# A change to a kernel

A Trainium2 kernel in raw Bass. Each change is traced through the code before it is run; then its result is given, and at the end why.

## The inputs

From the reference program:

~~~python
kernel_name = 'mk_hybrid_d1_jaxref_r8_c2da5f'
~~~

The reference program's inputs, by name, type and shape:

~~~text
L0_attn_a_x: float32 [16, 512, 128]
L0_attn_a_ln0_w: float32 [128]
L0_attn_a_ln0_b: float32 [128]
L0_attn_a_ln1_w: float32 [4, 128]
L0_attn_a_ln1_b: float32 [4, 128]
L0_attn_a_ln2_w: float32 [4, 128]
L0_attn_a_ln2_b: float32 [4, 128]
L0_attn_a_time_decay: float32 [4, 128]
L0_attn_a_time_first: float32 [4, 128]
L0_attn_a_tmk: float32 [4, 128]
L0_attn_a_tmv: float32 [4, 128]
L0_attn_a_tmr: float32 [4, 128]
L0_attn_a_Wk: float32 [4, 128, 128]
L0_attn_a_Wv: float32 [4, 128, 128]
L0_attn_a_Wr: float32 [4, 128, 128]
L0_attn_a_Wo: float32 [4, 128, 128]
L0_attn_a_cmk: float32 [4, 128]
L0_attn_a_cmr: float32 [4, 128]
L0_attn_a_Wck: float32 [4, 512, 128]
L0_attn_a_Wcv: float32 [4, 128, 512]
L0_attn_a_Wcr: float32 [4, 128, 128]
L0_attn_b_w_qkv: float32 [192, 128]
L0_attn_b_w_out: float32 [128, 64]
L0_attn_b_b_out: float32 [128]
L0_ffn_w_gate: float32 [352, 128]
L0_ffn_w_up: float32 [352, 128]
L0_ffn_w_down: float32 [128, 352]
~~~

## The kernel

This version passes the check below. Parts that the changes do not touch are left out, as marked.

~~~python
from contextlib import ExitStack
import concourse.bass as bass
from concourse import mybir
F32 = mybir.dt.float32
U32 = mybir.dt.uint32
I32 = mybir.dt.int32
ALU = mybir.AluOpType
ACT = mybir.ActivationFunctionType
AX = mybir.AxisListType.X
L, NB, T, C, F, I, D = 4, 16, 512, 128, 512, 352, 64
NT = T // 128
NR = L * NB
EPS = 1e-5
# ... lines 14 to 16 left out
STEP, FLOOR = 2.0 ** 22, 1.25 * 2.0 ** 22
# ... lines 18 to 24 stand in the diff
KC = [(0, 128), (128, 128), (256, 96)]
Q_AT = 58
FFN_AT = NR + 5
LN2_LAG = 6
EARLY = 10
ATT_AT, FFN2_AT = FFN_AT + 16, FFN_AT + 25
TICKS = FFN2_AT + 35
class Waits:
    def __init__(self, engine):
        self.engine, self.seen = engine, {}
    def wait_ge(self, semaphore, value):
        if value > self.seen.get(semaphore, 0):
            self.seen[semaphore] = value
            self.engine.wait_ge(semaphore, value)
class Steps:
    def __init__(self, semaphore):
        self.semaphore, self.n = semaphore, 0
    def next(self):
        self.n += 1
        return self.semaphore, 1
    def so_far(self):
        return self.semaphore, self.n
class Bank:
    def __init__(self, ap):
        self.ap, self.until = ap, (None, 0)
    def hand_over(self, semaphore, value):
        before, self.until = self.until, (semaphore, value)
        return before
def hybrid_program(nc, x_in, weights, vecs, rows, fp4w, qkv, wout, mask, ident, out):
    ctx = ExitStack()
    with ctx:
        def sb(name, shape, dt=F32):
            return ctx.enter_context(nc.sbuf_tensor(name, shape, dt))
        def ring(name, n, shape):
            return [sb(f"{name}{k}", shape) for k in range(n)]
# ... lines 60 to 81 stand in the diff
        WU = sb("WU", [128, I])
        WD = sb("WD", [128, 3, 128])
        wqkv = sb("wqkv", [64, 3, 128])
        AW = sb("AW", [128, 2, 128])
        wo_s = sb("wo_s", [64, 128])
        msk = sb("msk", [128, 128])
        idn = sb("idn", [128, 128])
        mhalf = sb("mhalf", [128, 2 * NT])
        ps = ctx.enter_context(nc.psum_tensor("ps", [128, 8, 512], F32))
        bank = [Bank(ps[:, k, :]) for k in range(8)]
# ... lines 92 to 99 stand in the diff
        dh1, dh2 = ring("dh1", 2, [128, T]), ring("dh2", 2, [128, T])
        xt, xk, xc, cr = [ring(k, 2, [128, T]) for k in ("xt", "xk", "xc", "cr")]
        kf = ring("kf", 3, [128, 4, T])
        big = sb("big", [128, 4, T])
        Wl = [W[:, l, :] for l in range(L)]
        hh = [Wl[k][:, 0:NT * I] for k in range(3)]
        qw, qm, qt = Wl[0][:, 0:NQ], Wl[1][:, 0:NQ], Wl[2][:, 0:NQ]
        hq = [[Wl[3][:, k * T:(k + 1) * T] for k in range(3)], [ed[0][:, 0, :], ed[0][:, 1, :], ed[1][:, 0, :]]]
# ... lines 108 to 116 stand in the diff
        iz = xi
        xsc = ring("xsc", 2, [128, 2, 32])
# ... lines 119 to 143 stand in the diff
        q_steps, q_y, q_xq, q_turned, wg_done, wu_done, wd_done = [sem(k) for k in (
            "q_steps", "q_y", "q_xq", "q_turned", "wg", "wu", "wd")]
        aw_mm, aw_done = sem("aw_mm"), sem("aw")
        f_res, fx_am, fx_s, fx_ri, fx_y, fx_m, fx_t, fx_q, fx_xq, f_turned, fx_done = [sem(k) for k in (
            "f_res", "fx_am", "fx_s", "fx_ri", "fx_y", "fx_m", "fx_t", "fx_q", "fx_xq", "f_turned", "fx")]
        g_mm, u_mm, silu_done, hu_done, fh_am, fh_s, fh_ri = [sem(k) for k in (
# ... lines 150 to 155 left out
        sim_mm, msk_done, amax_done, ap_done, ari_done, p_turned, pt_done, pv_mm, a_x = [sem(k) for k in (
            "sim_mm", "msk", "amax", "ap", "ari", "p_turned", "pt", "pv_mm", "a_x")]
        chunk = lambda a, j: a[:, j * 128:(j + 1) * 128]
        by_tok = lambda a: a[:, :].rearrange("p (j c) -> p j c", j=NT)
        to_toks = lambda k: row[:, k:k + 1, :].to_broadcast([128, NT, 128])
# ... lines 161 to 180 stand in the diff
                    last = e.bn_stats(g.of(g.st, n)[:, 2 * k:2 * k + 2, :].rearrange("p a s -> p (a s)"),
                                      src[:, k * 256:(k + 1) * 256].rearrange("p (a c) -> p c a", a=2))
# ... lines 183 to 205 stand in the diff
                return e.tensor_reduce(am, values, AX, ALU.max, apply_absolute_value=True)
            def block_scale(s, am):
                return e.tensor_scalar(s, am, SIXTH_UP, LEAST_UP, ALU.mult, ALU.max)
# ... lines 209 to 229 left out
            def init_stats(b):
                if 0 <= b < NB:
                    w.wait_ge(x_here[b if b < 4 else 3 + b // 4], 16 if b < 4 else 64)
                    stats(n_in, b, X[b])
            def init_affine(b):
# ... lines 235 to 262 stand in the diff
                    e.tensor_tensor_scan(pp[r % 2][:, 1:T + 1], col(wneg, r).to_broadcast([128, T]), pK[:, :], -1e38,
                                         ALU.add, ALU.max).then_inc(pp_done, 1)
            def sub_d(r):
                if 0 <= r < NR:
                    w.wait_ge(args_done, r - 1)
# ... lines 268 to 278 stand in the diff
                    w.wait_ge(v_mm, r + 1)
                    w.wait_ge(p_done, r - 1)
                    e.tensor_tensor(rv[r % 2][:, :], er[r % 2][:, :], pV[:, :], ALU.mult).then_inc(rv_done, 1)
# ... lines 282 to 307 left out
            def gated(r):
                if 0 <= r < NR:
# ... lines 310 to 312 left out
                    e.scalar_tensor_tensor(out=p[r % 2][:, :], in0=pV[:, :], scalar=1.0, in1=rv[r % 2][:, :],
                                           op0=ALU.add, op1=ALU.mult).then_inc(p_done, 1)
            def rwkv(r):
                if 0 <= r < NR:
# ... lines 317 to 326 stand in the diff
                    stats(n_2, r, X[r % NB])
            def mix_k(r):
                if 0 <= r < NR:
                    w.wait_ge(kf_mm[3], r - 1)
                    w.wait_ge(dh2_done, r + 1)
# ... lines 332 to 427 left out
            def a_add(n):
                if n in range(NB):
# ... lines 430 to 432 left out
                    for j in range(NT):
                        last = e.scalar_tensor_tensor(
                            out=chunk(X[n], j), in0=chunk(pKV, j), scalar=sm[n % 2][:, 0, j:j + 1], in1=chunk(X[n], j),
                            op0=ALU.mult, op1=ALU.add)
                    last.then_inc(a_x, 1)
            prepare_vectors()
            for t in range(TICKS):
                fh_sub(ffn_job(t - 7), 1)
# ... lines 441 to 447 stand in the diff
                bn1(t - 2)
# ... lines 449 to 456 left out
                gated(t - 6)
# ... lines 458 to 473 stand in the diff
                fx_scale(ffn_job(t - 2))
                mul_up(ffn_job(t - 5), 3)
# ... lines 476 to 487 stand in the diff
                mul_s1(t - 5)
                fh_inverse(ffn_job(t - 5))
                a_mask(att_job(t - 5), 0)
        def gpsimd():
            e = nc.gpsimd
            w, own = Waits(e), Steps(sem("gpsimd_steps"))
# ... lines 494 to 498 left out
            def roots(rs, st, done, scale=1.0, eps=EPS):
                k = st.shape[1]
                w.wait_ge(consts, PADS)
                e.tensor_scalar(rs[:, 2, :], st[:, :, 2], scale / 128.0, eps, ALU.mult, ALU.add).then_inc(*own.next())
                e.tensor_scalar(rs[:, 1, :], st[:, :, 1], -1.0, None, ALU.mult)
                w.wait_ge(*own.so_far())
                e.tensor_tensor(rs[:, 0, :], rs[:, 2, :], mhalf[:, 0:k], ALU.pow).then_inc(*own.next())
                w.wait_ge(*own.so_far())
                e.tensor_tensor(rs[:, 1, :], rs[:, 1, :], rs[:, 0, :], ALU.mult).then_inc(done, 1)
# ... lines 508 to 514 left out
            def weights_divided(u):
                if u == 0:
                    w.wait_ge(q_steps, 3)
                    e.tensor_tensor(blocks(qw), blocks(qw), spread(wsc[:, 0, :], NQ // 16), ALU.mult).then_inc(q_y, 1)
            def weights_scaled(u):
# ... lines 520 to 539 stand in the diff
                    w.wait_ge(bb_done, r + 1)
                    e.tensor_tensor(er[r % 2][:, :], er[r % 2][:, :], bb[r % 2][:, 0:T], ALU.add).then_inc(den_done, 1)
# ... lines 542 to 601 left out
            for t in range(TICKS):
# ... lines 603 to 614 left out
                fh_scaled(ffn_job(t - 9), 1)
# ... lines 616 to 622 stand in the diff
                weights_scaled(t - Q_AT - 5)
        def scalar():
            e = nc.scalar
            w = Waits(e)
            def normalise(g, n, src, dst):
                rs = g.of(g.rs, n)
                w.wait_ge(g.nr, n + g.lag + 1)
                for j in range(NT):
                    last = e.activation(chunk(dst, j), chunk(src, j), ACT.Identity, bias=rs[:, 1, j:j + 1],
                                        scale=rs[:, 0, j:j + 1])
                last.then_inc(g.z, 1)
# ... lines 634 to 636 left out
            def weights_kept():
                for n, (dst, scale, done) in enumerate(((WG, 1.0, wg_done), (WU, 1.0, wu_done))):
                    w.wait_ge(q_turned, n + 1)
                    e.activation(dst[:, :], pT[:, 0:I], ACT.Copy, scale=scale).then_inc(done, 1)
                w.wait_ge(q_turned, 3)
                for n, (o, k) in enumerate(KC):
                    last = e.activation(WD[0:k, n, :], pT[0:k, o:o + 128], ACT.Copy)
                last.then_inc(wd_done, 1)
# ... lines 645 to 672 stand in the diff
                    w.wait_ge(*lent_V[r])
                    w.wait_ge(r_mm, r + 1)
# ... lines 675 to 681 stand in the diff
                    e.activation(ed[r % 2][:, 0, :], dd[r % 2][:, :], ACT.Relu, bias=col(ew, r))
                    e.activation(ed[r % 2][:, 1, :], dd[r % 2][:, :], ACT.Relu, bias=col(wneg, r), scale=-1.0).then_inc(args_done, 1)
            def exp_d(r):
                if 0 <= r < NR:
                    w.wait_ge(*lent_T[r])
                    w.wait_ge(args_done, r + 1)
                    e.activation(pT[:, :], ed[r % 2][:, 0, :], ACT.Exp, scale=-1.0).then_inc(ed_done, 1)
            def exp_k(r):
                if 0 <= r < NR:
                    w.wait_ge(args_done, r + 1)
                    e.activation(ed[r % 2][:, 1, :], ed[r % 2][:, 1, :], ACT.Exp, scale=-1.0).then_inc(ek_done, 1)
# ... lines 693 to 699 stand in the diff
                    w.wait_ge(den_done, r + 1)
                    e.activation(rc[r % 2][:, :], er[r % 2][:, :].bitcast(I32), ACT.Exp, bias=SEED,
                                 scale=-LN2 / 2.0 ** 23).then_inc(seed_done, 1)
            def square_1(r):
                if 0 <= r < NR:
# ... lines 705 to 714 stand in the diff
                    w.wait_ge(xc_done, r - 1)
                    w.wait_ge(turned2, r + 1)
                    e.activation(h2[r % 2][:, 1:T + 1], pT[:, :], ACT.Identity, bias=v_of(r, LN2B),
                                 scale=v_of(r, LN2W)).then_inc(h2_done, 1)
# ... lines 719 to 729 left out
            def tanh_c(r):
                if 0 <= r < NR:
                    w.wait_ge(x_done, r - 1)
                    w.wait_ge(cr_mm, r + 1)
                    e.activation(cr[r % 2][:, :], pR[:, :], ACT.Tanh, scale=0.5).then_inc(cr_done, 1)
# ... lines 735 to 743 stand in the diff
                if n in range(2 * NB):
                    w.wait_ge(argr_done, NR)
                    w.wait_ge(args_done, NR)
                    w.wait_ge(u_mm, NT * n - NT)
# ... lines 748 to 808 left out
            def a_exp(n, i):
                if n in range(NB):
                    size, s = (i + 1) * 128, sm[n % 2]
# ... lines 812 to 816 left out
            def keep_pt(n, j):
                if n in range(NB):
                    w.wait_ge(pv_mm, n - 1)
                    w.wait_ge(p_turned, NT * n + j + 1)
# ... lines 821 to 835 stand in the diff
                relu(t - 11, 2)
# ... lines 837 to 839 left out
                keep_pt(att_job(t - 7), 1)
# ... lines 841 to 847 stand in the diff
                keep_ag(att_job(t - 5))
# ... lines 849 to 851 left out
                keep_ax(att_job(t - 4))
# ... lines 853 to 859 stand in the diff
                init_z(t - 1)
# ... lines 861 to 869 left out
        def tensor():
# ... lines 871 to 876 left out
            def weights_turned():
# ... lines 878 to 884 left out
                for o, k in KC:
                    last = e.transpose(pT[0:k, o:o + 128], qw[:, Q_D + o:Q_D + o + k], idn[:, :])
                last.then_inc(q_turned, 1)
            def folded():
                w.wait_ge(att_here, 48)
                w.wait_ge(*bT.hand_over(aw_done, 1))
                e.matmul(pT[:, 0:128], wqkv[:, 0, :], wqkv[:, 1, :], start=True, stop=True)
                e.matmul(pT[:, 128:256], wqkv[:, 2, :], wo_s[:, :], start=True, stop=True).then_inc(aw_mm, 1)
            def weights_in(u):
                if u == 0:
                    weights_turned()
                    folded()
            def turn1(r):
                if 0 <= r < NR:
                    w.wait_ge(small_here, 48)
                    w.wait_ge(*bT.hand_over(h1_done, r + 1))
                    w.wait_ge(n_1.z, r + 1)
                    turn(pT, z1[r % 2], turned1)
            def keys(r):
                if 0 <= r < NR:
                    w.wait_ge(*bK.hand_over(d_done, r + 1))
                    w.wait_ge(w_here[r // NB], 16)
# ... lines 907 to 932 stand in the diff
            def lend_T(r):
                if 0 <= r < NR:
                    lent_T[r] = bT.hand_over(aa_done, r + 1)
            def lend_V(r):
                if 0 <= r < NR:
                    lent_V[r] = bV.hand_over(p_done, r + 1)
# ... lines 939 to 950 stand in the diff
                    w.wait_ge(*bT.hand_over(h2_done, r + 1))
                    w.wait_ge(n_2.z, r + 1)
                    turn(pT, z2[r % 2], turned2)
# ... lines 954 to 958 left out
            def ff_gate(r):
                if 0 <= r < NR:
                    w.wait_ge(*bR.hand_over(cr_done, r + 1))
                    w.wait_ge(xc_done, r + 1)
                    for j in range(NT):
                        last = e.matmul(chunk(pR, j), chunk(xc[r % 2], j), w_of(r, WCR), start=True, stop=True)
                    last.then_inc(cr_mm, 1)
            def ff_values(r, half):
                if 0 <= r < NR:
# ... lines 968 to 973 stand in the diff
                                            start=f == 0 and j == 0, stop=f == 3, skip_group_check=True)
                    if half:
                        last.then_inc(kv_mm, 1)
# ... lines 977 to 1049 left out
            def p_turn(n, j):
                if n in range(NB):
                    w.wait_ge(*bY[j].hand_over(pt_done, NT * n + j + 1))
                    w.wait_ge(ap_done, NT * n + NT)
                    for i in range(j, NT):
                        last = e.transpose(chunk(pY[j], i), P[n % 2][:, i, j * 128:(j + 1) * 128], idn[:, :])
                    last.then_inc(p_turned, 1)
            def p_values(n):
                if n in range(NB):
                    w.wait_ge(*bKV.hand_over(a_x, n + 1))
                    w.wait_ge(av_done, n + 1)
                    w.wait_ge(pt_done, NT * n + NT)
                    for i in range(NT):
                        for j in range(i + 1):
                            last = e.matmul(chunk(pKV, i), PT[n % 2][:, j, i * 128:(i + 1) * 128], chunk(av[n % 3], j),
                                            start=j == 0, stop=j == i)
                    last.then_inc(pv_mm, 1)
            for t in range(TICKS):
                lend_T(t - 7)
                f_gate(ffn_job(t - 6), 1)
                keys(t - 6)
# ... lines 1071 to 1096 left out
                a_keys(att_job(t - 5))
# ... lines 1098 to 1103 stand in the diff
                ff_values(t - 12, 1)
# ... lines 1105 to 1113 left out
        def sync():
            e = nc.sync
            w = Waits(e)
            for b in range(NB):
# ... lines 1118 to 1121 left out
                if b % 4 == 1:
                    e.dma_start(W[:, b // 4, :], weights[:, b // 4, :]).then_inc(w_here[b // 4], 16)
            for d, s in ((wqkv[:, :, :], qkv), (wo_s[:, :], wout), (msk[:, :], mask)):
                e.dma_start(d, s).then_inc(att_here, 16)
            w.wait_ge(kv_mm, NB)
# ... lines 1127 to 1133 stand in the diff
                w.wait_ge(f_x, NB + n + 1)
                e.dma_start(out[n].rearrange("(j p) c -> p j c", p=128), by_tok(X[n])).then_inc(stored, 16)
# ... lines 1136 to 1150 left out
    vecs = np.stack([a(n) for n in ("ln1_w", "ln1_b", "ln2_w", "ln2_b", "time_decay", "time_first", "tmk", "tmv",
                                    "tmr", "cmk", "cmr")]).transpose(2, 0, 1)
    rows = np.stack([np.broadcast_to(v, (128, 128)) for v in (a("ln0_w"), a("ln0_b"), g["L0_attn_b_b_out"])], axis=1)
# ... lines 1154 to 1171 left out
~~~

## The check

Each version is built for the chip and then run in the instruction-level simulator with its race detector on. The run must end, and the outputs must be finite and agree with the reference within bounds. A version can fail by a data race, a semaphore race, a deadlock, NaN or inf, wrong values, a read of memory that it has not written, or a refusal by the build. The simulator fills memory that was never written with NaN and refuses most reads of bytes that still belong to an earlier tile.

## Change 1, to the kernel above

~~~diff
--- before.py
+++ after.py
@@ -18,7 +18,9 @@
 LN2 = 0.6931471805599453
 SEED = LN2 * (127.0 - 0.04367744889921346)
 CUBIC, LEAD = 0.9991106956842978, 1.000889996847986
-CAP = 30.0
+CAP, BIG = 30.0, 3.0e38
+ROOT_SEED = LN2 * 63.5 - 0.18117945103602753
+ROOT_B, ROOT_C, ROOT_R = 1.2010822484555626, 1.4256689734683168, 1.8119322349731568
 WK, WV, WR, WO, WCK, WCR, WCV, NW = 0, 1, 2, 3, 4, 8, 9, 13
 LN1W, LN1B, LN2W, LN2B, TD, TF, TMK, TMV, TMR, CMK, CMR, NV = range(12)
 Q_G, Q_U, Q_D, NQ = 0, 384, 768, 1120
@@ -60,22 +62,22 @@
         def sem(name):
             return ctx.enter_context(nc.semaphore("s_" + name))
         class Norm:
-            def __init__(self, name, size, lag=0, beside=None):
+            def __init__(self, name, size, lag=0, beside=None, rows=3):
                 self.size, self.lag = size, lag
                 self.stats, self.z = sem(name + "_stats"), sem(name + "_z")
                 if beside:
                     self.nr, self.st2, self.rs2, at = beside.nr, beside.st2, beside.rs2, NT
                 else:
                     self.nr, at = sem(name + "_nr"), 0
-                    self.st2, self.rs2 = ring(name + "_st", size, [128, 2 * NT, 3]), ring(name + "_rs", size, [128, 3, 2 * NT])
+                    self.st2, self.rs2 = ring(name + "_st", size, [128, 2 * NT, 3]), ring(name + "_rs", size, [128, rows, 2 * NT])
                 self.st, self.rs = [k[:, at:at + NT, :] for k in self.st2], [k[:, :, at:at + NT] for k in self.rs2]
                 self.of = lambda r, n: r[(n + lag) % size]
         X = [sb(f"X{b}", [128, T]) for b in range(NB)]
         W = sb("W", [128, L, NW * 128])
-        W2 = sb("W2", [128, L, 128])
         vec = sb("vec", [128, NV, L])
         ew = sb("ew", [128, L])
         wneg = sb("wneg", [128, L])
+        capt = sb("capt", [128, L])
         omt = sb("omt", [128, 3, L])
         row = sb("row", [128, 3, 128])
         WG = sb("WG", [128, I])
@@ -92,8 +94,9 @@
         bT, bK, bV, bO, bF0, bF1, bR, bKV = bank
         pT, pK, pV, pO, pF0, pF1, pR, pKV = [k.ap for k in bank]
         z1, z2 = ring("z1", 2, [128, T]), ring("z2", 2, [128, T])
-        h1, h2 = ring("h1", 3, [128, T + 1]), ring("h2", 2, [128, T + 1])
+        h1, h2 = ring("h1", 2, [128, T + 1]), ring("h2", 2, [128, T + 1])
         sr, p = ring("sr", 3, [128, T]), ring("p", 2, [128, T])
+        xv = ring("xv", 2, [128, T])
         pp, aa, bb = [ring(k, 2, [128, T + 1]) for k in ("pp", "aa", "bb")]
         dd, ed, er = ring("d", 2, [128, T]), ring("ed", 2, [128, 2, T]), ring("er", 2, [128, T])
         s1, rv, rc, ag = [ring(k, 2, [128, T]) for k in ("s1", "rv", "rc", "ag")]
@@ -108,9 +111,9 @@
         fz, fx, th = z1 + [h1[0][:, 0:T]], dd, er
         bX, pX, bG, pG, bU, pU = bK, pK, [bV, bF0], [pV, pF0], [bO, bF1], [pO, pF1]
         pM = ps[:, 6:8, 0:I]
-        lent_T, lent_O, lent_V, lent_X, lent_Y, lent_M = {}, {}, {}, {}, {}, {}
+        lent_T, lent_O, lent_P, lent_V, lent_X, lent_Y, lent_M = {}, {}, {}, {}, {}, {}, {}
         az, ax, av = z2, xc, sr
-        WE = big[:, 0, :].rearrange("p (k c) -> p k c", k=4)
+        WE = big[:, 0:2, :].rearrange("p a (k c) -> p (a k) c", k=4)
         P, PT = [kf[1], big], [kf[2], kf[0]]
         bS, pS, bY, pY = [bF0, bF1, bR, bF0], [pF0, pF1, pR, pF0], [bT, bO, bT, bO], [pT, pO, pT, pO]
         xi = ring("xi", 2, [128, T])
@@ -119,25 +122,24 @@
         hsc, ham = ring("hsc", 2, [128, 2, 88]), ring("ham", 2, [128, 11, 9])
         wsc = sb("wsc", [128, 2, 70])
         sm = ring("sm", 2, [128, 3, NT])
-        n_in, n_1 = Norm("in", 2), Norm("ln1", 3)
+        n_in, n_1 = Norm("in", 2), Norm("ln1", 3, rows=7)
         n_2 = Norm("ln2", 3, LN2_LAG, n_1)
         n_f, n_a = Norm("ff", 2), Norm("at", 2)
         x_here = [sem(f"x_here{b}") for b in range(4)] + [sem(f"x_here{4 * b}_on") for b in range(1, 4)]
         w_here = [sem(f"w_here{l}") for l in range(L)]
         small_here, att_here, fp4_here, stored = sem("small_here"), sem("att_here"), sem("fp4_here"), sem("stored")
         xi_here = [sem("xi_here0"), sem("xi_here1")]
-        consts, ew_done, wneg_done, omt_done, w_mixed, we_done = [sem(k) for k in (
-            "consts", "ew", "wneg", "omt", "w_mixed", "we")]
-        in_w, in_x = sem("in_w"), sem("in_x")
-        turned1, h1_done, dh1_done, xt_done, xr_done, k_done, v_mm, r_mm, sr_done = [sem(k) for k in (
-            "turned1", "h1", "dh1", "xt", "xr", "k", "v_mm", "r_mm", "sr")]
+        consts, ew_done, vecs_done, w_mixed, we_done = [sem(k) for k in ("consts", "ew", "vecs", "w_mixed", "we")]
+        in_x, root_v_done, root_seeded = sem("in_x"), sem("root_v"), sem("root_seed")
+        turned1, h1_done, dh1_done, xt_done, xr_done, xv_done, k_done, v_mm, r_mm, sr_done = [sem(k) for k in (
+            "turned1", "h1", "dh1", "xt", "xr", "xv", "k", "v_mm", "r_mm", "sr")]
         pp_done, d_done, args_done, argr_done, ed_done, ek_done, er_done = [sem(k) for k in (
             "pp", "d", "args", "argr", "ed", "ek", "er")]
         rv_done, s1_done, bb_done, aa_done, den_done, seed_done, y_done, ps_done, sq1_done = [sem(k) for k in (
             "rv", "s1", "bb", "aa", "den", "seed", "y", "ps", "sq1")]
         u_done, num_done, p_done, rwkv_done = [sem(k) for k in ("u", "num", "gated", "rwkv")]
-        wo_mm, xa_done, turned2, h2_done, dh2_done, xk_done, xc_done = [sem(k) for k in (
-            "wo_mm", "xa", "turned2", "h2", "dh2", "xk", "xc")]
+        xp_done, wo_mm, xa_done, turned2, h2_done, dh2_done, xk_done, xc_done = [sem(k) for k in (
+            "xp", "wo_mm", "xa", "turned2", "h2", "dh2", "xk", "xc")]
         kf_mm, relu_done = [[sem(f"{k}{f}") for f in range(4)] for k in ("kf_mm", "relu")]
         sq_done = [sem("kfsq0"), sem("kfsq1")]
         cr_mm, cr_done, kv_mm, gate_done, x_done = [sem(k) for k in ("cr_mm", "cr", "kv_mm", "gate", "x")]
@@ -161,20 +163,24 @@
         blocks = lambda a: a.rearrange("p (k b) -> p k b", b=16)
         spread = lambda s, n: s.unsqueeze(2).to_broadcast([128, n, 16])
         w_of = lambda r, k: W[:, r // NB, k * 128:(k + 1) * 128]
-        w2_of = lambda r: W2[:, r // NB, :]
         v_of = lambda r, k: vec[:, k, r // NB:r // NB + 1]
         col = lambda a, r: a[:, r // NB:r // NB + 1]
         halves = lambda a, k: a[:, k * 2 * I:(k + 1) * 2 * I]
         by_two = lambda a: a.rearrange("p (a b) -> p a b", a=2)
-        PADS = 1 + 11
-        W_OPS = 4
+        PADS = 1 + 10
+        VECS = 3
+        W_OPS = 2
         def ffn_job(t):
             return t - FFN_AT if FFN_AT <= t < FFN_AT + NB else t - FFN2_AT + NB if FFN2_AT <= t < FFN2_AT + NB else None
         def att_job(t):
             return t - ATT_AT if ATT_AT <= t < ATT_AT + NB else None
+        def root_slot(s):
+            lo, hi = 0 if s < NR else NT, 2 * NT if s >= LN2_LAG else NT
+            return n_1.rs2[s % 3][:, :, lo:hi], n_1.st2[s % 3][:, lo:hi, :]
         def vector():
             e = nc.vector
-            w = Waits(e)
+            w, own = Waits(e), Steps(sem("vector_steps"))
+            root_a_at, root_h_at, root_t_at, root_w_at, root_y_at = {}, {}, {}, {}, {}
             def stats(g, n, src):
                 w.wait_ge(g.nr, n + g.lag - g.size + 1)
                 for k in range(NT // 2):
@@ -183,23 +189,21 @@
                 last.then_inc(g.stats, 1)
             def prepare_vectors():
                 w.wait_ge(small_here, 48)
-                e.tensor_scalar(omt[:, :, :], vec[:, TMK:TMR + 1, :], -1.0, 1.0, ALU.mult, ALU.add).then_inc(omt_done, 1)
+                e.tensor_scalar(omt[:, :, :], vec[:, TMK:TMR + 1, :], -1.0, 1.0, ALU.mult, ALU.add).then_inc(vecs_done, 1)
+                e.tensor_scalar(capt[:, :], vec[:, TF, :], -1.0, CAP, ALU.mult, ALU.add).then_inc(vecs_done, 1)
                 w.wait_ge(ew_done, 1)
-                e.tensor_scalar(wneg[:, :], ew[:, :], -1.0, None, ALU.mult).then_inc(wneg_done, 1)
+                e.tensor_scalar(wneg[:, :], ew[:, :], -1.0, None, ALU.mult).then_inc(vecs_done, 1)
             def prepare(u):
                 if u in (0, 4, 8, 12):
                     prepare_layer(u // 4)
             def prepare_layer(l):
                 wk = lambda k, n=1: W[:, l, k * 128:(k + n) * 128]
                 w.wait_ge(w_here[l], 16)
-                w.wait_ge(omt_done, 1)
-                e.tensor_scalar(W2[:, l, :], wk(WV), omt[:, TMV - TMK, l:l + 1], None, ALU.mult).then_inc(w_mixed, 1)
                 e.tensor_scalar(wk(WO), wk(WO), -0.5 * LEAD, None, ALU.mult).then_inc(w_mixed, 1)
                 e.tensor_scalar(wk(WCV, 4), wk(WCV, 4), 0.5, None, ALU.mult).then_inc(w_mixed, 1)
-                w.wait_ge(w_mixed, W_OPS * l + 1)
-                e.tensor_scalar(wk(WV), wk(WV), vec[:, TMV, l:l + 1], None, ALU.mult).then_inc(w_mixed, 1)
                 if l == 0:
-                    for k, (matrix, mix) in enumerate(((WK, TMK), (WR, TMR))):
+                    w.wait_ge(vecs_done, 1)
+                    for k, (matrix, mix) in enumerate(((WK, TMK), (WV, TMV), (WR, TMR))):
                         e.tensor_scalar(WE[:, 2 * k, :], wk(matrix), vec[:, mix, 0:1], None, ALU.mult)
                         e.tensor_scalar(WE[:, 2 * k + 1, :], wk(matrix), omt[:, mix - TMK, 0:1], None, ALU.mult).then_inc(we_done, 1)
             def block_max(am, values):
@@ -235,28 +239,83 @@
                 if 0 <= b < NB:
                     w.wait_ge(small_here, 48)
                     w.wait_ge(n_in.z, b + 1)
-                    e.tensor_tensor(by_tok(iz[b % 2]), by_tok(iz[b % 2]), to_toks(0), ALU.mult).then_inc(in_w, 1)
-                    w.wait_ge(in_w, b + 1)
+                    e.tensor_tensor(by_tok(iz[b % 2]), by_tok(iz[b % 2]), to_toks(0), ALU.mult).then_inc(in_x, 1)
+                    w.wait_ge(in_x, 2 * b + 1)
                     e.tensor_tensor(by_tok(X[b]), by_tok(iz[b % 2]), to_toks(1), ALU.add).then_inc(in_x, 1)
             def bn1(r):
                 if 0 <= r < NR:
-                    w.wait_ge(in_x if r < NB else x_done, r % NB + 1 if r < NB else r - NB + 1)
+                    w.wait_ge(in_x if r < NB else x_done, 2 * r + 2 if r < NB else r - NB + 1)
                     stats(n_1, r, X[r % NB])
+            def root_v(s):
+                if 0 <= s < NR + LN2_LAG:
+                    rs, st = root_slot(s)
+                    w.wait_ge(n_1.stats, min(s + 1, NR))
+                    w.wait_ge(n_2.stats, s - LN2_LAG + 1)
+                    w.wait_ge(root_seeded, s - 2)
+                    e.tensor_scalar(rs[:, 2, :], st[:, :, 2], 1.0 / 128.0, EPS, ALU.mult, ALU.add).then_inc(root_v_done, 1)
+            def root_a(s):
+                if 0 <= s < NR + LN2_LAG:
+                    rs, _ = root_slot(s)
+                    w.wait_ge(root_seeded, s + 1)
+                    e.scalar_tensor_tensor(out=rs[:, 5, :], in0=rs[:, 2, :], scalar=-1.0, in1=rs[:, 3, :],
+                                           op0=ALU.mult, op1=ALU.mult).then_inc(*own.next())
+                    root_a_at[s] = own.so_far()
+            def root_h(s):
+                if 0 <= s < NR + LN2_LAG:
+                    rs, _ = root_slot(s)
+                    w.wait_ge(*root_a_at[s])
+                    e.tensor_tensor(rs[:, 4, :], rs[:, 5, :], rs[:, 3, :], ALU.mult).then_inc(*own.next())
+                    root_h_at[s] = own.so_far()
+            def root_t(s):
+                if 0 <= s < NR + LN2_LAG:
+                    rs, _ = root_slot(s)
+                    w.wait_ge(*root_h_at[s])
+                    e.scalar_tensor_tensor(out=rs[:, 5, :], in0=rs[:, 4, :], scalar=ROOT_B, in1=rs[:, 4, :],
+                                           op0=ALU.add, op1=ALU.mult).then_inc(*own.next())
+                    root_t_at[s] = own.so_far()
+            def root_w(s):
+                if 0 <= s < NR + LN2_LAG:
+                    rs, _ = root_slot(s)
+                    w.wait_ge(*root_t_at[s])
+                    e.scalar_tensor_tensor(out=rs[:, 6, :], in0=rs[:, 5, :], scalar=ROOT_C, in1=rs[:, 3, :],
+                                           op0=ALU.add, op1=ALU.mult).then_inc(*own.next())
+                    root_w_at[s] = own.so_far()
+            def root_y(s):
+                if 0 <= s < NR + LN2_LAG:
+                    rs, _ = root_slot(s)
+                    w.wait_ge(n_1.z, min(s - 2, NR))
+                    w.wait_ge(n_2.z, s - LN2_LAG - 2)
+                    w.wait_ge(*root_w_at[s])
+                    e.scalar_tensor_tensor(out=rs[:, 0, :], in0=rs[:, 4, :], scalar=ROOT_R, in1=rs[:, 6, :],
+                                           op0=ALU.add, op1=ALU.mult).then_inc(*own.next())
+                    root_y_at[s] = own.so_far()
+            def root_m(s):
+                if 0 <= s < NR + LN2_LAG:
+                    rs, st = root_slot(s)
+                    w.wait_ge(*root_y_at[s])
+                    e.scalar_tensor_tensor(out=rs[:, 1, :], in0=st[:, :, 1], scalar=-1.0, in1=rs[:, 0, :],
+                                           op0=ALU.mult, op1=ALU.mult).then_inc(n_1.nr, 1)
             def mix_t(r):
                 if EARLY <= r < NR:
                     w.wait_ge(k_done, r - 1)
                     w.wait_ge(dh1_done, r + 1 - EARLY)
-                    e.scalar_tensor_tensor(out=xt[r % 2][:, :], in0=dh1[r % 2][:, :], scalar=v_of(r, TMK), in1=h1[r % 3][:, 0:T],
+                    e.scalar_tensor_tensor(out=xt[r % 2][:, :], in0=dh1[r % 2][:, :], scalar=v_of(r, TMK), in1=h1[r % 2][:, 0:T],
                                            op0=ALU.mult, op1=ALU.add).then_inc(xt_done, 1)
             def mix_rt(r):
                 if EARLY <= r < NR:
                     w.wait_ge(r_mm, r - 2)
                     w.wait_ge(dh1_done, r + 1 - EARLY)
-                    e.scalar_tensor_tensor(out=sr[r % 3][:, :], in0=dh1[r % 2][:, :], scalar=v_of(r, TMR), in1=h1[r % 3][:, 0:T],
+                    e.scalar_tensor_tensor(out=sr[r % 3][:, :], in0=dh1[r % 2][:, :], scalar=v_of(r, TMR), in1=h1[r % 2][:, 0:T],
                                            op0=ALU.mult, op1=ALU.add).then_inc(xr_done, 1)
+            def mix_v(r):
+                if EARLY <= r < NR:
+                    w.wait_ge(v_mm, r - 1)
+                    w.wait_ge(dh1_done, r + 1 - EARLY)
+                    e.scalar_tensor_tensor(out=xv[r % 2][:, :], in0=dh1[r % 2][:, :], scalar=v_of(r, TMV), in1=h1[r % 2][:, 0:T],
+                                           op0=ALU.mult, op1=ALU.add).then_inc(xv_done, 1)
             def scan_pp(r):
                 if 0 <= r < NR:
-                    w.wait_ge(wneg_done, 1)
+                    w.wait_ge(vecs_done, VECS)
                     w.wait_ge(consts, PADS)
                     w.wait_ge(d_done, r - 1)
                     w.wait_ge(k_done, r + 1)
@@ -268,11 +327,6 @@
                     w.wait_ge(argr_done, r - 1)
                     w.wait_ge(pp_done, r + 1)
                     e.tensor_tensor(dd[r % 2][:, :], pK[:, :], pp[r % 2][:, 0:T], ALU.subtract).then_inc(d_done, 1)
-            def arg_r(r):
-                if 0 <= r < NR:
-                    w.wait_ge(rwkv_done, r - 1)
-                    w.wait_ge(d_done, r + 1)
-                    e.tensor_scalar(er[r % 2][:, :], dd[r % 2][:, :], v_of(r, TF), CAP, ALU.add, ALU.min).then_inc(argr_done, 1)
             def mul_rv(r):
                 if 0 <= r < NR:
                     w.wait_ge(er_done, r + 1)
@@ -317,10 +371,6 @@
                     w.wait_ge(u_done, r + 1)
                     e.scalar_tensor_tensor(out=rc[r % 2][:, :], in0=er[r % 2][:, :], scalar=2.0, in1=pO[:, :],
                                            op0=ALU.subtract, op1=ALU.mult).then_inc(rwkv_done, 1)
-            def add_xa(r):
-                if 0 <= r < NR:
-                    w.wait_ge(wo_mm, r + 1)
-                    e.tensor_tensor(X[r % NB][:, :], X[r % NB][:, :], pO[:, :], ALU.add).then_inc(xa_done, 1)
             def bn2(r):
                 if 0 <= r < NR:
                     w.wait_ge(xa_done, r + 1)
@@ -441,7 +491,6 @@
                 scan_bb(t - 6)
                 a_max(att_job(t - 6), 0)
                 scan_aa(t - 6)
-                add_xa(t - 8)
                 f_bn(ffn_job(t + 1))
                 a_mask(att_job(t - 6), 1)
                 gate(t - 12)
@@ -458,16 +507,19 @@
                 sub_d(t - 5)
                 mul_u(t - 7)
                 bn2(t - 8)
+                root_v(t - 2)
                 rwkv(t - 7)
                 fx_max(ffn_job(t - 2))
                 a_bn(att_job(t - 2))
                 init_stats(t)
+                root_a(t - 2)
                 a_add(att_job(t - 7))
                 fx_add(ffn_job(t - 3))
                 mul_up(ffn_job(t - 5), 1)
                 fx_sub(ffn_job(t - 3))
+                root_h(t - 2)
                 mix_t(t - 4)
-                arg_r(t - 5)
+                root_t(t - 2)
                 fh_add(ffn_job(t - 6), 0)
                 init_affine(t - 1)
                 mul_up(ffn_job(t - 5), 2)
@@ -476,12 +528,16 @@
                 fh_sub(ffn_job(t - 6), 0)
                 weights_scales(t - Q_AT + 4)
                 fh_max(ffn_job(t - 5))
+                root_w(t - 2)
                 mix_r(t - 9)
+                root_y(t - 2)
                 mix_rt(t - 5)
+                mix_v(t - 5)
                 fx_inverse(ffn_job(t - 2))
                 prepare(t - 2)
                 weights_rounded(t - Q_AT - 3)
                 fh_scale(ffn_job(t - 5))
+                root_m(t - 2)
                 mix_k(t - 9)
                 fh_add(ffn_job(t - 6), 1)
                 mul_rv(t - 5)
@@ -520,20 +576,33 @@
                 if u == 0:
                     w.wait_ge(q_steps, 7)
                     e.tensor_tensor(blocks(qw), blocks(qt), spread(wsc[:, 1, :], NQ // 16), ALU.mult).then_inc(q_xq, 1)
-            def rsqrts(s):
-                if 0 <= s < NR + LN2_LAG:
-                    lo, hi = 0 if s < NR else NT, 2 * NT if s >= LN2_LAG else NT
-                    w.wait_ge(n_1.z, min(s - 2, NR))
-                    w.wait_ge(n_2.z, s - LN2_LAG - 2)
-                    w.wait_ge(n_1.stats, min(s + 1, NR))
-                    w.wait_ge(n_2.stats, s - LN2_LAG + 1)
-                    roots(n_1.rs2[s % 3][:, :, lo:hi], n_1.st2[s % 3][:, lo:hi, :], n_1.nr)
+            def normalise(g, n, src, dst):
+                rs = g.of(g.rs, n)
+                w.wait_ge(g.nr, n + g.lag + 1)
+                for j in range(NT):
+                    last = e.tensor_scalar(chunk(dst, j), chunk(src, j), rs[:, 0, j:j + 1], rs[:, 1, j:j + 1], ALU.mult, ALU.add)
+                last.then_inc(g.z, 1)
+            def norm1(r):
+                if 0 <= r < NR:
+                    w.wait_ge(turned1, r - 1)
+                    normalise(n_1, r, X[r % NB], z1[r % 2])
+            def norm2(r):
+                if 0 <= r < NR:
+                    w.wait_ge(turned2, r - 1)
+                    normalise(n_2, r, X[r % NB], z2[r % 2])
             def sub_dh1(r):
                 if EARLY <= r < NR:
                     w.wait_ge(xt_done, r - 1 - EARLY)
                     w.wait_ge(xr_done, r - 1 - EARLY)
+                    w.wait_ge(xv_done, r - 1 - EARLY)
                     w.wait_ge(h1_done, r + 1)
-                    e.tensor_tensor(dh1[r % 2][:, :], h1[r % 3][:, 1:T + 1], h1[r % 3][:, 0:T], ALU.subtract).then_inc(dh1_done, 1)
+                    e.tensor_tensor(dh1[r % 2][:, :], h1[r % 2][:, 1:T + 1], h1[r % 2][:, 0:T], ALU.subtract).then_inc(dh1_done, 1)
+            def arg_r(r):
+                if 0 <= r < NR:
+                    w.wait_ge(vecs_done, VECS)
+                    w.wait_ge(rwkv_done, r - 1)
+                    w.wait_ge(d_done, r + 1)
+                    e.tensor_scalar(er[r % 2][:, :], dd[r % 2][:, :], col(capt, r), -BIG, ALU.min, ALU.max).then_inc(argr_done, 1)
             def add_den(r):
                 if 0 <= r < NR:
                     w.wait_ge(rv_done, r + 1)
@@ -616,7 +685,9 @@
                 add_den(t - 8)
                 add_xb(t - 14)
                 sub_dh(t - 11)
-                rsqrts(t - 4)
+                arg_r(t - 7)
+                norm1(t - 5)
+                norm2(t - 10)
                 init_rsqrt(t - 2)
                 fh_divided(ffn_job(t - 8), 1)
                 f_rsqrt(ffn_job(t - 2))
@@ -645,28 +716,32 @@
             def folded_kept():
                 w.wait_ge(aw_mm, 1)
                 e.activation(AW[:, :, :], pT[:, 0:256].rearrange("p (a b) -> p a b", a=2), ACT.Copy).then_inc(aw_done, 1)
+            def root_seed(s):
+                if 0 <= s < NR + LN2_LAG:
+                    rs, _ = root_slot(s)
+                    w.wait_ge(n_1.nr, s - 2)
+                    w.wait_ge(root_v_done, s + 1)
+                    e.activation(rs[:, 3, :], rs[:, 2, :].bitcast(I32), ACT.Exp, bias=ROOT_SEED,
+                                 scale=-LN2 / 2.0 ** 24).then_inc(root_seeded, 1)
             def init_z(b):
                 if 0 <= b < NB:
-                    w.wait_ge(in_x, b - 1)
+                    w.wait_ge(in_x, 2 * b - 2)
                     normalise(n_in, b, X[b], iz[b % 2])
             def weights_out(u):
                 if u == 0:
                     weights_kept()
                     folded_kept()
-            def norm1(r):
-                if 0 <= r < NR:
-                    w.wait_ge(turned1, r - 1)
-                    normalise(n_1, r, X[r % NB], z1[r % 2])
             def keep_h1(r):
                 if 0 <= r < NR:
                     w.wait_ge(consts, PADS)
-                    w.wait_ge(v_mm, r - 2)
-                    w.wait_ge(k_done, min(r - 2, EARLY))
-                    w.wait_ge(r_mm, min(r - 2, EARLY))
-                    w.wait_ge(xt_done, r - 2 - EARLY)
-                    w.wait_ge(xr_done, r - 2 - EARLY)
+                    for early_use in (k_done, v_mm, r_mm):
+                        w.wait_ge(early_use, min(r - 1, EARLY))
+                    w.wait_ge(dh1_done, r - 1 - EARLY)
+                    w.wait_ge(xt_done, r - 1 - EARLY)
+                    w.wait_ge(xr_done, r - 1 - EARLY)
+                    w.wait_ge(xv_done, r - 1 - EARLY)
                     w.wait_ge(turned1, r + 1)
-                    e.activation(h1[r % 3][:, 1:T + 1], pT[:, :], ACT.Identity, bias=v_of(r, LN1B),
+                    e.activation(h1[r % 2][:, 1:T + 1], pT[:, :], ACT.Identity, bias=v_of(r, LN1B),
                                  scale=v_of(r, LN1W)).then_inc(h1_done, 1)
             def tanh_r(r):
                 if 0 <= r < NR:
@@ -675,7 +750,7 @@
                     e.activation(pV[:, :], pR[:, :], ACT.Tanh, scale=0.5).then_inc(sr_done, 1)
             def args(r):
                 if 0 <= r < NR:
-                    w.wait_ge(wneg_done, 1)
+                    w.wait_ge(vecs_done, VECS)
                     w.wait_ge(s1_done, r - 1)
                     w.wait_ge(bb_done, r - 1)
                     w.wait_ge(d_done, r + 1)
@@ -693,7 +768,7 @@
             def exp_r(r):
                 if 0 <= r < NR:
                     w.wait_ge(argr_done, r + 1)
-                    e.activation(er[r % 2][:, :], er[r % 2][:, :], ACT.Exp).then_inc(er_done, 1)
+                    e.activation(er[r % 2][:, :], er[r % 2][:, :], ACT.Exp, bias=v_of(r, TF)).then_inc(er_done, 1)
             def seeds(r):
                 if 0 <= r < NR:
                     w.wait_ge(wo_mm, r - 1)
@@ -705,10 +780,15 @@
                     w.wait_ge(*lent_O[r])
                     w.wait_ge(y_done, r + 1)
                     e.activation(pO[:, :], er[r % 2][:, :], ACT.Square, bias=-1.0).then_inc(sq1_done, 1)
-            def norm2(r):
-                if 0 <= r < NR:
-                    w.wait_ge(turned2, r - 1)
-                    normalise(n_2, r, X[r % NB], z2[r % 2])
+            def put_xa(r):
+                if 0 <= r < NR:
+                    w.wait_ge(*lent_P[r])
+                    w.wait_ge(in_x if r < NB else x_done, 2 * r + 2 if r < NB else r - NB + 1)
+                    e.activation(pO[:, :], X[r % NB][:, :], ACT.Copy).then_inc(xp_done, 1)
+            def keep_xa(r):
+                if 0 <= r < NR:
+                    w.wait_ge(wo_mm, r + 1)
+                    e.activation(X[r % NB][:, :], pO[:, :], ACT.Copy).then_inc(xa_done, 1)
             def keep_h2(r):
                 if 0 <= r < NR:
                     w.wait_ge(xk_done, r - 1)
@@ -735,9 +815,10 @@
             def f_z(n):
                 if n in range(2 * NB):
                     w.wait_ge(turned1, NR)
-                    w.wait_ge(v_mm, NR)
                     w.wait_ge(xt_done, NR - EARLY)
                     w.wait_ge(xr_done, NR - EARLY)
+                    w.wait_ge(xv_done, NR - EARLY)
+                    w.wait_ge(dh1_done, NR - EARLY)
                     w.wait_ge(f_turned, n - 2)
                     normalise(n_f, n, X[n % NB], fz[n % 3])
             def keep_fx(n):
@@ -821,15 +902,18 @@
                     e.activation(PT[n % 2][:, j, j * 128:T], pY[j][:, j * 128:T], ACT.Copy).then_inc(pt_done, 1)
             prepare_vectors()
             for t in range(TICKS):
+                root_seed(t - 3)
                 square(t - 12, 1)
                 args(t - 6)
                 tanh_c(t - 11)
                 silu(ffn_job(t - 5), 0)
                 fh_magic(ffn_job(t - 7), 1)
                 seeds(t - 7)
+                put_xa(t - 8)
                 keep_hq(ffn_job(t - 8), 1)
                 f_z(ffn_job(t - 2))
                 keep_h1(t - 4)
+                keep_xa(t - 8)
                 exp_r(t - 6)
                 exp_k(t - 6)
                 exp_d(t - 6)
@@ -841,7 +925,6 @@
                 a_exp(att_job(t - 6), 0)
                 keep_av(att_job(t - 6))
                 weights_out(t - Q_AT - 15)
-                norm2(t - 9)
                 square(t - 11, 0)
                 keep_pt(att_job(t - 7), 2)
                 keep_pt(att_job(t - 7), 3)
@@ -853,7 +936,6 @@
                 keep_hq(ffn_job(t - 8), 2)
                 a_exp(att_job(t - 6), 3)
                 fx_magic(ffn_job(t - 3))
-                norm1(t - 3)
                 silu(ffn_job(t - 5), 1)
                 fh_magic(ffn_job(t - 6), 0)
                 silu(ffn_job(t - 5), 2)
@@ -907,26 +989,31 @@
                     if r < EARLY:
                         w.wait_ge(we_done, 1)
                         w.wait_ge(h1_done, r + 1)
-                        e.matmul(pK[:, :], WE[:, 0, :], h1[r % 3][:, 1:T + 1], start=True, stop=False)
-                        e.matmul(pK[:, :], WE[:, 1, :], h1[r % 3][:, 0:T], start=False, stop=True).then_inc(k_done, 1)
+                        e.matmul(pK[:, :], WE[:, 0, :], h1[r % 2][:, 1:T + 1], start=True, stop=False)
+                        e.matmul(pK[:, :], WE[:, 1, :], h1[r % 2][:, 0:T], start=False, stop=True).then_inc(k_done, 1)
                     else:
                         w.wait_ge(xt_done, r + 1 - EARLY)
                         e.matmul(pK[:, :], w_of(r, WK), xt[r % 2][:, :], start=True, stop=True).then_inc(k_done, 1)
             def values(r):
                 if 0 <= r < NR:
                     w.wait_ge(*bV.hand_over(s1_done, r + 1))
-                    w.wait_ge(w_mixed, W_OPS * (r // NB + 1))
-                    w.wait_ge(h1_done, r + 1)
-                    e.matmul(pV[:, :], w_of(r, WV), h1[r % 3][:, 1:T + 1], start=True, stop=False)
-                    e.matmul(pV[:, :], w2_of(r), h1[r % 3][:, 0:T], start=False, stop=True).then_inc(v_mm, 1)
-            def receptance(r):
-                if 0 <= r < NR:
-                    w.wait_ge(*bR.hand_over(sr_done, r + 1))
+                    w.wait_ge(w_here[r // NB], 16)
                     if r < EARLY:
                         w.wait_ge(we_done, 2)
                         w.wait_ge(h1_done, r + 1)
-                        e.matmul(pR[:, :], WE[:, 2, :], h1[r % 3][:, 1:T + 1], start=True, stop=False)
-                        e.matmul(pR[:, :], WE[:, 3, :], h1[r % 3][:, 0:T], start=False, stop=True).then_inc(r_mm, 1)
+                        e.matmul(pV[:, :], WE[:, 2, :], h1[r % 2][:, 1:T + 1], start=True, stop=False)
+                        e.matmul(pV[:, :], WE[:, 3, :], h1[r % 2][:, 0:T], start=False, stop=True).then_inc(v_mm, 1)
+                    else:
+                        w.wait_ge(xv_done, r + 1 - EARLY)
+                        e.matmul(pV[:, :], w_of(r, WV), xv[r % 2][:, :], start=True, stop=True).then_inc(v_mm, 1)
+            def receptance(r):
+                if 0 <= r < NR:
+                    w.wait_ge(*bR.hand_over(sr_done, r + 1))
+                    if r < EARLY:
+                        w.wait_ge(we_done, 3)
+                        w.wait_ge(h1_done, r + 1)
+                        e.matmul(pR[:, :], WE[:, 4, :], h1[r % 2][:, 1:T + 1], start=True, stop=False)
+                        e.matmul(pR[:, :], WE[:, 5, :], h1[r % 2][:, 0:T], start=False, stop=True).then_inc(r_mm, 1)
                     else:
                         w.wait_ge(xr_done, r + 1 - EARLY)
                         e.matmul(pR[:, :], w_of(r, WR), sr[r % 3][:, :], start=True, stop=True).then_inc(r_mm, 1)
@@ -939,12 +1026,16 @@
             def lend_O(r):
                 if 0 <= r < NR:
                     lent_O[r] = bO.hand_over(rwkv_done, r + 1)
+            def lend_P(r):
+                if 0 <= r < NR:
+                    lent_P[r] = bO.hand_over(xa_done, r + 1)
             def output(r):
                 if 0 <= r < NR:
-                    w.wait_ge(*bO.hand_over(xa_done, r + 1))
+                    w.wait_ge(xp_done, r + 1)
                     w.wait_ge(rwkv_done, r + 1)
+                    w.wait_ge(w_mixed, W_OPS * (r // NB + 1))
                     for j in range(NT):
-                        last = e.matmul(chunk(pO, j), chunk(rc[r % 2], j), w_of(r, WO), start=True, stop=True)
+                        last = e.matmul(chunk(pO, j), chunk(rc[r % 2], j), w_of(r, WO), start=False, stop=True, skip_group_check=True)
                     last.then_inc(wo_mm, 1)
             def turn2(r):
                 if 0 <= r < NR:
@@ -968,6 +1059,7 @@
                     if half == 0:
                         w.wait_ge(*bKV.hand_over(gate_done, r + 1))
                     w.wait_ge(sq_done[half], r + 1)
+                    w.wait_ge(w_mixed, W_OPS * (r // NB + 1))
                     for f in (2 * half, 2 * half + 1):
                         for j in range(NT):
                             last = e.matmul(chunk(pKV, j), kf[r % 3][:, f, j * 128:(j + 1) * 128], w_of(r, WCV + f),
@@ -1098,6 +1190,7 @@
                 turn1(t - 4)
                 values(t - 6)
                 ff_keys(t - 11, 3)
+                lend_P(t - 9)
                 lend_O(t - 8)
                 output(t - 8)
                 p_turn(att_job(t - 7), 2)
@@ -1127,7 +1220,7 @@
             w.wait_ge(cr_mm, NB)
             e.dma_start(qw, fp4w).then_inc(fp4_here, 16)
             for n in range(NB):
-                w.wait_ge(in_x, NB)
+                w.wait_ge(in_x, 2 * NB)
                 w.wait_ge(f_res, n - 1)
                 e.dma_start(by_tok(xi[n % 2]), x_in[n].rearrange("(j p) c -> p j c", p=128)).then_inc(xi_here[n % 2], 16)
             for n in range(NB):
~~~

### Trace

1. Hunks in order.
   - Constants: BIG and the ROOT_* values.
   - Norm gains `rows`; W2 goes, `capt` and `xv` come, and h1 shrinks from 3 slots to 2.
   - WE grows to 8 blocks of `big`; PADS 11, VECS 3, W_OPS 2.
   - `in_w` folds into `in_x`; the omt and wneg semaphores become `vecs_done`.
   - Vector gains root_v, a, h, t, w, y, m and mix_v; it loses add_xa and arg_r.
   - GpSimd gains norm1, norm2 and arg_r; it loses rsqrts.
   - Scalar gains root_seed, put_xa and keep_xa; exp_r takes a bias.
   - TensorE: `values` has an early and a late form, `output` uses `start=False`, and lend_P is new on bank bO.
   - Sync waits for `in_x` at 2*NB.

2. Space, in bytes per partition.
   - X 32768 and W 26624 give 59392. vec, ew, wneg, capt and omt (272) and row (1536) give 61200.
   - WG, WU, WD 4352, wqkv 1536, AW 1024, wo, msk, idn 1536 and mhalf 32 give 69680.
   - z 8192, h 8208, sr and p 10240, xv 4096 and pp/aa/bb 12312 give 112728.
   - dd, ed, er 16384, the s1 group 16384, dh 8192 and the xt group 16384 give 170072.
   - kf 24576, big 8192, xsc 512 and xi 4096 give 207448.
   - hsc 1408, ham 792, wsc 560, sm 96 and the norms 2112 give 212416.
   - The Trainium skill's SBUF size table leaves about 208 KiB, which is 212992. Rounding each tensor to 32 bytes adds about 448, giving 212864. It fits narrowly, with the allocator's own constants not visible.

3. `in_x`: batch b increments to 2b+1, waits for 2b+1, then reaches 2b+2. bn1 waits 2r+2. init_z(b) waits 2b-2, which is both operations of b-2, the last user of `iz[b % 2]`. Sync waits 32. One engine makes every increment, so no count is ambiguous.

4. `vecs_done`: omt gives 1, capt 2, wneg 3, all on Vector. WE needs omt and waits 1. scan_pp, args and arg_r wait 3. `w_mixed` gets two increments per layer, and both output and ff_values wait 2(l+1). WE blocks 0/1, 2/3 and 4/5 hold K, V and R, matched by `we_done` 1, 2 and 3 and by the matmuls. The view `p a (k c) -> p (a k) c` has uniform step 128.

5. Does h1 with two slots lose a reader? keep_h1(2) waits k, v and r at 1, the matmuls of r=0. keep_h1(11) waits 10, covering r=9. keep_h1(12) waits `dh1_done`, `xt_done`, `xr_done` and `xv_done` at 1, which is r=10. keep_h1(63) waits 52, r=61. Every reader is named. The pads are h 4 plus 6, hence 10, plus mhalf. f_z reuses h1[0] after all four counts reach 54. Where receptance stands in the tick is left out.

6. xv: mix_v(r) waits `v_mm` at r-1, so values(r-2) has read the slot. values(10) waits `xv_done` 1. sub_dh1(12) waits `xv_done` 1 before rewriting dh1[0]. W's WV is no longer scaled, and xv = dh1*tmv + h_prev carries the mix. The algebra holds.

7. Root slots. At s=3, root_v writes row 2 after `root_seeded` 1. root_seed(3) writes row 3 after `nr` 1, which root_m(0) gives after every row 3 reader. root_y(3) writes row 0 after `n_1.z` 1, and root_y(9) also waits `n_2.z` 1. Rows 5, 4, 5, 6, 0 are chained by `own` waits, so the Trainium skill's warning that same-engine read-after-write needs a semaphore is met. s=69 uses columns NT:2NT only, and stats of ln2 63 are waited as 64.

8. Root values: the seed gives v*y0² between 0.696 and 0.739. At h=-0.739, t=-0.3415, w=1.0842 y0, and the last factor 1.0729 gives 1.1633, against 1/sqrt(0.739)=1.1633. At h=-0.7 the product is 1.195, also right. `bias=ROOT_SEED` has the form of `bias=SEED`, and an immediate bias is legal for ACTIVATE.

9. arg_r: min(dd, CAP-TF) followed by Exp with bias TF equals the old capped sum. dd is SBUF, so GpSimd may read it. sub_d waits `argr_done` r-1 before reuse, and the two-scalar tensor_scalar operands are fp32.

10. Deadlock? Vector tick T stops in root_a(T-2) for scalar tick T+1's first item, so all of scalar tick T must avoid later Vector work.
    - args(T-6) needs sub_d of tick T-1.
    - seeds(T-7) needs add_den, GpSimd tick T+1, which needs mul_rv of tick T-2 and scan_bb of tick T-1.
    - keep_h1(T-4) needs norm1 at GpSimd T+1, which needs root_m of tick T-2.
    - exp_r(T-6) needs arg_r at GpSimd T+1, with sub_d of tick T-1.
    - mul_rv(T-5) needs values at tensor T+1; its mix_v(T-5) stands earlier in the same Vector tick.

    No cycle appears in printed lines. The places of sub_dh1, tanh_r and receptance are left out.

11. Bank bO: lend_O(r) at tick r+8 returns (`xa_done`, r). lend_P(r) at tick r+9, before lend_O(r+1), returns (`rwkv_done`, r+1). So square_1 follows keep_xa(r-1), put_xa follows rwkv(r), output waits `xp_done` and `rwkv_done`, and keep_xa waits `wo_mm`. On scalar, keep_xa(t-8) stands before exp_r; in the printed ticks square_1 is not ahead of it. No bank conflict. put_xa's X is guarded by `in_x` or `x_done`, and norm1's read of X is over, through turned1 and the chain to `wo_mm`.

12. Does `start=False` add X? Scalar writes do not change written-bits. In the recurrent phase the printed TensorE writers of bO are only these matmuls, none with start, so no bit is cleared. The Trainium skill says the bits are all set after `nrt_init` and a first kernel accumulates everywhere. Then output(0) adds to X, and output(63) too. FFN and attention, which take bO later, come after. If the bits began clear, r=0 would lose X and give wrong values; on hardware after another kernel that can happen. No printed priming matmul closes this, only the fresh-process state does.

13. Weighing: orders and counts close throughout. The riskiest new access is the accumulation onto Scalar's pO, ordered by `w.wait_ge(xp_done, r + 1)`, with its bits resting on the fresh state. Ranked behind it are wrong values from clear bits, then a hidden tick position causing a hang, then space. The forecast is a pass.

Verdict before the run: it passes the check (chance of passing: 69 in 100).

### Result

The version was refused by the build.

~~~text
AssertionError: ran out of SBUF while allocating tensor at_rs1 (dt.float32[128, 3, 8]); need 96B, have 64B (base=229280, top=229344)
  line 127, in hybrid_program: n_f, n_a = Norm("ff", 2), Norm("at", 2)
  line 72, in __init__: self.st2, self.rs2 = ring(name + "_st", size, [128, 2 * NT, 3]), ring(name + "_rs", size, [128, rows, 2 * NT])
  line 61, in ring: return [sb(f"{name}{k}", shape) for k in range(n)]
  line 59, in sb: return ctx.enter_context(nc.sbuf_tensor(name, shape, dt))
~~~

## Trying a fix

The build stops at `at_rs1`, the last tensor of `Norm("at", 2)`: it needs 96 bytes per partition, and from base 229280 to top 229344 only 64 remain. The shortage is 32 bytes. Step 2 of the trace estimated that the total fits with 128 bytes to spare, but left the allocator's own constants open. The change sets the shortage off with `rows=7`: each of the three `ln1_rs` tensors grows from 3 * 8 * 4 = 96 bytes to 7 * 8 * 4 = 224. A repair must free at least 32 bytes without touching live data. Row 6 holds only the product of `root_w`, whose input row 5 is dead after that instruction. Writing the product over row 5 permits `rows=6`, 192 bytes each, and frees 96 bytes using printed lines alone.

~~~diff
--- before.py
+++ after.py
@@ -123,5 +123,5 @@
         wsc = sb("wsc", [128, 2, 70])
         sm = ring("sm", 2, [128, 3, NT])
-        n_in, n_1 = Norm("in", 2), Norm("ln1", 3, rows=7)
+        n_in, n_1 = Norm("in", 2), Norm("ln1", 3, rows=6)
         n_2 = Norm("ln2", 3, LN2_LAG, n_1)
         n_f, n_a = Norm("ff", 2), Norm("at", 2)
@@ -278,5 +278,5 @@
                     rs, _ = root_slot(s)
                     w.wait_ge(*root_t_at[s])
-                    e.scalar_tensor_tensor(out=rs[:, 6, :], in0=rs[:, 5, :], scalar=ROOT_C, in1=rs[:, 3, :],
+                    e.scalar_tensor_tensor(out=rs[:, 5, :], in0=rs[:, 5, :], scalar=ROOT_C, in1=rs[:, 3, :],
                                            op0=ALU.add, op1=ALU.mult).then_inc(*own.next())
                     root_w_at[s] = own.so_far()
@@ -287,5 +287,5 @@
                     w.wait_ge(n_2.z, s - LN2_LAG - 2)
                     w.wait_ge(*root_w_at[s])
-                    e.scalar_tensor_tensor(out=rs[:, 0, :], in0=rs[:, 4, :], scalar=ROOT_R, in1=rs[:, 6, :],
+                    e.scalar_tensor_tensor(out=rs[:, 0, :], in0=rs[:, 4, :], scalar=ROOT_R, in1=rs[:, 5, :],
                                            op0=ALU.add, op1=ALU.mult).then_inc(*own.next())
                     root_y_at[s] = own.so_far()
~~~

At `at_rs1` the space becomes 64 + 96 = 160 bytes against 96, and no later SBUF tensor is printed. `root_w` waits for `root_t`, `root_y` waits for `root_w`, and the slot's next `root_a` follows `root_m` through `nr` and `root_seeded`, so row 5 has no new race. What the refusal may have hidden weighs more: the initial written-bits under `start=False`, and deadlocks resting on tick positions left out. A pass is still likelier than not. Chance of passing: 73 in 100.

The patched version stopped with an error in the simulator.

~~~text
RuntimeError: I-108: start=False matmul into ps where no matmul of this kernel has set or cleared has_written, so whether it accumulates depends on what an earlier kernel left behind; that is only well-defined onto zeroed PSUM (memset it first, or use start=True)
~~~

### A second try, on top of the first

The first patch cured the space fault; the run now shows another that it hid. The simulator refuses I-108, a matmul with `start=False` into `ps` where no matmul of the kernel has yet set or cleared the written-bits. Step 12 of the trace saw that state and trusted the fresh-process bits. `put_xa(0)` copies X into `pO`, Scalar writes leave the bits alone, and `output(0)` is the first printed matmul into that bank. The change turned its `start=True` into `start=False`. A repair must set the bits of all 512 columns before `square_1(0)` first uses `pO`. `keys(0)` is suitable: `WE` and `h1` are already waited for there, and its `k_done` also covers an earlier matmul. A memset would not serve, because X must be the seed.

~~~diff
--- before.py
+++ after.py
@@ -990,4 +990,7 @@
                         w.wait_ge(we_done, 1)
                         w.wait_ge(h1_done, r + 1)
+                        if r == 0:
+                            w.wait_ge(*bO.hand_over(k_done, 1))
+                            e.matmul(pO[:, :], WE[:, 0, :], h1[0][:, 1:T + 1], start=True, stop=True)
                         e.matmul(pK[:, :], WE[:, 0, :], h1[r % 2][:, 1:T + 1], start=True, stop=False)
                         e.matmul(pK[:, :], WE[:, 1, :], h1[r % 2][:, 0:T], start=False, stop=True).then_inc(k_done, 1)
~~~

The extra matmul writes all of `pO` with finite data and sets every bit there. `lend_O(0)` then returns (`k_done`, 1), so `square_1(0)` waits for it, and no printed matmul with `start=True` enters this bank before `output(63)`. No count changes, and the new wait adds no cycle, since the chain to `y_done` already passes through `k_done`. Left are ticks left out, where a deadlock or a race could hide, and the numerical bounds. Chance of passing: 80 in 100.

The patched version passed the check.

The run confirms both repairs together in the simulator, not on a chip. They cure both faults and give up little: one added matmul and the separate row 6. The need stated in the second try, "before `square_1(0)` first uses `pO`", is too strict: the bits have to be set before `put_xa(0)` writes its seed. Its "adds no cycle" rests partly on the left-out lines around `y_done`.

## Why change 1 failed

Space is judged by what the allocator itself leaves, inferred below as 229344 - 16512 = 212832 bytes, a little below the roughly 208 KiB of the Trainium skill's SBUF size table. Before the change the rounded total was 212480, 352 below the limit inferred from the message, and net growth of 384 used that up.

The second fault has another rule. By the Trainium skill's PSUM page, a matmul without `start=True` adds only where the written-bit is set. Only TensorE instructions change the bits, and they persist from one kernel to the next. Until the change, `output` used `start=True` and `add_xa` added X on Vector, so earlier bits could not matter.

Once the space fault is cured, and without a priming matmul, a clear bit on a chip would make `output(0)` overwrite X without an error. The matmul in `keys(0)` sets the bits in every column and quadrant of `pO`.

On a chip. The build refuses this version, so no program exists and nothing reaches a chip.

The trace in hindsight. Step 2 went wrong at its end: "It fits narrowly, with the allocator's own constants not visible." Its sum, 212416 raw and 212864 rounded, agrees with a recount of the printed tensors. The assumption was that the approximate 208 KiB is the allocator's limit to the byte. The message gives addresses and no total. Taken with that sum, they put the start at 16512, 128 bytes above 16384, and the top 32 below 229376.

The printed code offered a better comparison. The version before the change sums to 212480, so only that much was proven to fit, and the change asked for 384 more. Step 13 then ranked space last, although its margin was the thinnest measured in the trace.

Step 12 named the missing priming matmul and still let the fresh-process state close the question. That state is no guarantee, and the simulator refused to rely on it.

To carry over. When a change adds SBUF tensors to a nearly full kernel, compare its rounded total with the total known to build. Treat a margin of a few hundred bytes under the page's approximate 208 KiB as unproven. When a matmul accumulates onto data other than zero that another engine wrote, find the earlier matmul of the same kernel that sets the bits of all its columns and quadrants before that data is written, and see that no matmul clears them in between.
